# A change to a kernel

A Trainium2 kernel in raw Bass. Each change is traced through the code before it is run; then its result is given, and at the end why.

## The inputs

From the reference program:

~~~python
kernel_name = 'mk_prb_d2_jaxref_r8_e03c52'
~~~

The reference program's inputs, by name, type and shape:

~~~text
L0_attn_x: float32 [8, 512, 128]
L0_attn_W_q: float32 [128, 128]
L0_attn_W_dkv: float32 [128, 32]
L0_attn_W_uk: float32 [32, 128]
L0_attn_W_uv: float32 [32, 128]
L0_attn_W_o: float32 [128, 128]
L0_attn_ln_gamma: float32 [32]
L0_attn_ln_beta: float32 [32]
L0_ffn_Wg: float32 [128, 8]
L0_ffn_bg: float32 [8]
L0_ffn_W1: float32 [8, 128, 512]
L0_ffn_b1: float32 [8, 512]
L0_ffn_W2: float32 [8, 512, 128]
L0_ffn_b2: float32 [8, 128]
L1_attn_cons_vec: float32 [16]
L1_attn_Wq: float32 [128, 128]
L1_attn_bq: float32 [128]
L1_attn_Wk: float32 [128, 128]
L1_attn_bk: float32 [128]
L1_attn_Wv: float32 [128, 128]
L1_attn_bv: float32 [128]
L1_attn_cg_W: float32 [128, 16]
L1_attn_cg_b: float32 [16]
L1_attn_am_W: float32 [16, 16]
L1_attn_am_b: float32 [16]
L1_attn_ca_Win: float32 [128, 384]
L1_attn_ca_bin: float32 [384]
L1_attn_ca_Wout: float32 [128, 128]
L1_attn_ca_bout: float32 [128]
L1_attn_mc_Win: float32 [128, 384]
L1_attn_mc_bin: float32 [384]
L1_attn_mc_Wout: float32 [128, 128]
L1_attn_mc_bout: float32 [128]
L1_attn_Wo: float32 [128, 128]
L1_attn_bo: float32 [128]
L1_ffn_w1_w: float32 [512, 128]
L1_ffn_w1_s: float32 [512]
L1_ffn_w2_w: float32 [512, 128]
L1_ffn_w2_s: float32 [512]
L1_ffn_h1_w: float32 [512, 512]
L1_ffn_h1_s: float32 [512]
L1_ffn_h2_w: float32 [512, 512]
L1_ffn_h2_s: float32 [512]
L1_ffn_w3_w: float32 [128, 512]
L1_ffn_w3_s: float32 [128]
~~~

## The kernel

This version passes the check below. Parts that the changes do not touch are left out, as marked.

~~~python
from contextlib import ExitStack
from dataclasses import dataclass
import numpy as np
import concourse.bass as bass
from concourse import mybir
P = 128
F32 = mybir.dt.float32
F16 = mybir.dt.float16
BF16 = mybir.dt.bfloat16
ACT = mybir.ActivationFunctionType
ALU = mybir.AluOpType
AX = mybir.AxisListType
B, T, D = 8, 512, 128
NC = T // P
NH, HD = 16, 8
NG, GH = 4, 4
MH, MD = 4, 32
E, HC = 8, 4
LAT = 32
EPS = 1e-5
CAUSAL_W = 0.7
META_W = (0.9 - 0.8) / 0.2 * 0.3
WIDE = [("l0_q", 128), ("l0_qr", 128), ("l0_o", 128), ("l1_q", 128), ("l1_k", 128), ("l1_v", 128),
        ("cg", 128), ("l1_o", 128), ("ca_q", 128), ("ca_k", 128), ("ca_v", 128), ("ca_o", 128),
        ("mc_q", 128), ("mc_k", 128), ("mc_v", 128), ("mc_o", 128), ("dkv", LAT), ("gate", E)]
COLS = [("bq", 1), ("bk", 1), ("ca_bq", 1), ("ca_bk", 1), ("mc_bq", 1), ("mc_bk", 1),
# ... lines 27 to 33 left out
    at, out = 0, {}
# ... lines 35 to 38 left out
def constants():
    ident = np.eye(P, dtype=np.float32)
    q, k = np.arange(P)[:, None], np.arange(P)[None, :]
    mask = np.where(k > q, np.float32(-1e30), np.float32(0))
# ... lines 43 to 48 left out
    cos_rows = np.tile(np.concatenate([cos, cos]), (NH, 1))
    sin_rows = np.tile(np.concatenate([-sin, sin]), (NH, 1))
# ... lines 51 to 59 stand in the diff
    b: int
    gr: int
    start: int
# ... lines 63 to 101 stand in the diff
AT.update({("fb", o): 134 + 2 * o for o in range(HC)})
AT.update({("glu", o): 135 + 2 * o for o in range(HC)})
AT.update({("glu_low", o): 136 + 2 * o for o in range(HC)})
for n_, at_ in ((1, 143), (2, 157)):
    AT.update({(f"g{n_}", o): at_ + 2 * o for o in range(HC)})
# ... lines 107 to 126 stand in the diff
XNS = numbered(["x_norm", "x1_norm"])
XLS = numbered(["xl0", "xl1"])
OCS = numbered(["ca_mul", "mc_mul"])
ROPES = numbered(["q0_sum", "k0_sum"])
def build(nc, x_in, wide_in, lat_in, cols_in, rows_in, const_in, split_in, am_in, cons_in, b2_in, out):
    WIDE_AT, n_wide = places(WIDE)
    COLS_AT, n_cols = places(COLS)
    ROWS_AT, n_rows = places(ROWS)
# ... lines 135 to 165 stand in the diff
    for g in GROUPS:
        totals[g.n % 2] += 16 if g.main >= 0 else 16 * MH
        QMAX[g.n] = totals[g.n % 2]
    SENT, LOWS, sent, lows = {}, {}, [0, 0], [0, 0]
    for at, name, w, b, n in sorted((time(at, b), name, w, b, n) for at, name, w, n in SPLITS for b in range(B)):
# ... lines 171 to 175 left out
    ctx = ExitStack()
    with ctx:
        def sb(name, shape, dt=F32):
            return ctx.enter_context(nc.sbuf_tensor(name, shape, dt))
        wide = sb("wide", [P, n_wide])
        latw = sb("latw", [LAT, 3 * 128])
        cols = sb("cols", [P, n_cols])
        rows = sb("rows", [P, n_rows])
# ... lines 184 to 190 stand in the diff
        neghalf = sb("neghalf", [P, NC])
        mod_bias = sb("mod_bias", [P, 1])
        half_s1 = sb("half_s1", [P, HC])
        s12 = sb("s12", [P, HC])
        ca_bo7 = sb("ca_bo7", [P, 1])
        mc_bo15 = sb("mc_bo15", [P, 1])
        def W(name):
            a, b = WIDE_AT[name]
            return wide[:, a:b]
        def V(name, i=0, n=P):
            a, _ = COLS_AT[name]
            return cols[0:n, a + i:a + i + 1]
# ... lines 203 to 205 left out
        def C(name):
            a, b = CONST_AT[name]
            return const[:, a:b]
# ... lines 209 to 213 left out
        xT = sb("xT", [P, T])
        xT1 = sb("xT1", [P, T])
# ... lines 216 to 218 left out
        mv = sb("mv", [P, NC, 2])
        ve = sb("ve", [P, NC])
        rstd = sb("rstd", [P, NC])
        latn = sb("latn", [P, NC, LAT])
        latT = sb("latT", [LAT, T])
        r_a = sb("r_a", [P, T])
        r_b = sb("r_b", [P, T])
# ... lines 226 to 233 left out
        vc = sb("vc", [P, NC, D])
        negmax = sb("negmax", [P, 2, NC, GH], F16)
        mrow = sb("mrow", [GH, 2, T], F16)
        probs = sb("probs", [P, 2, GH, T])
        osb = sb("osb", [P, 2, T])
        rden = sb("rden", [P, NC, NH])
        onorm = sb("onorm", [P, NC, NH, HD])
        oT = sb("oT", [P, T])
# ... lines 242 to 248 stand in the diff
        h32 = sb("h32", [P, HC, T])
        hm = sb("hm", [P, 2, T])
        lg = sb("lg", [P, NC, E])
# ... lines 252 to 254 left out
        gates = sb("gates", [P, NC, E])
        cmp1 = r_a[:, 0:NC * E * E].rearrange("p (c e f) -> p c e f", e=E, f=E)
        cmp2 = r_b[:, 0:NC * E * E].rearrange("p (c e f) -> p c e f", e=E, f=E)
        am, cons = r_a[0:16, 128:256], r_a[0:16, 256:257]
# ... lines 259 to 261 left out
        psum = ctx.enter_context(nc.psum_tensor("banks", [P, 8, 512], F32))
        SCO, TRA, OUT, M, U, N = 0, 2, 4, 5, 6, 7
        SCALE = {True: float(HD) ** -0.5, False: float(MD) ** -0.5}
        sems = {}
        def sem(name):
            if name not in sems:
                sems[name] = ctx.enter_context(nc.semaphore(name))
            return sems[name]
        stage = probs[:, :, :, :].rearrange("p a g t -> p a (g t)")
        late = h32[:, :, :].rearrange("p h t -> p (h t)")
# ... lines 272 to 284 stand in the diff
            n = 3 * len(parts)
            j = 0
            for (a_hi, a_lo, b_hi, b_lo) in parts:
                for a, b in ((a_hi, b_hi), (a_hi, b_lo), (a_lo, b_hi)):
                    last = mm(bank, cols_, a, b, j == 0, j == n - 1)
                    j += 1
            return last
        def ch(c):
            return slice(c * P, (c + 1) * P)
# ... lines 294 to 297 left out
        def taken(engine, bank, name, b):
            engine.wait_ge(sem(f"{bank}_taken"), BANK[bank][name, b] + 1)
        def full(engine, bank, name, b):
            engine.wait_ge(sem(f"{bank}_full"), FULL[bank][name, b] + 1)
# ... lines 302 to 309 stand in the diff
                    c, pair = j // 2, j % 2
                    kw, _ = width(g, c)
                    if j == 0:
                        if main(g):
                            pe.wait_ge(sem(f"kq{g.gr}"), 32 * (g.main // NG + 1))
# ... lines 315 to 325 left out
                def max_rows(g):
                    pe.wait_ge(sem("max"), 16 * (g.n + 1))
                    own("m", "mrow", g.n)
                    for c in range(NC):
                        last = mm(M, ch(c), negmax[:, g.n % 2, c, :], ident16[:, :], True, True, rows_=slice(0, GH))
                    last.then_inc(sem("m_full"), 1)
                def trans(g, j):
                    c, pair = j // 2, j % 2
                    _, q0 = width(g, c)
                    if j == 0:
                        pe.wait_ge(sem(f"qmax{g.n % 2}"), QMAX[g.n])
                    for s in range(2):
                        h, tile = 2 * pair + s, 2 * (8 * g.n + j) + s
                        if tile >= 2:
                            pe.wait_ge(sem("exp"), tile - 1)
                        if main(g):
                            lhsT, rhs = kp[32 * h:32 * h + 32, g.gr, ch(c)], qs[32 * h:32 * h + 32, g.gr, q0:T]
                        else:
                            lhsT, rhs = kc[0:97, h, ch(c)], qc[0:97, h, q0:T]
                        mm(TRA + s, slice(q0, T), lhsT, rhs, True, True).then_inc(sem("trans"), 1)
# ... lines 346 to 349 left out
                        pe.wait_ge(sem("exp"), GH * (NC * g.n + c + 1))
# ... lines 351 to 373 left out
                        last = nc.tensor.transpose(psum[:, bank, ch(c)], xn[:, c, :], C("ident"))
# ... lines 375 to 381 left out
                def opening(G):
                    if (b := due(G, "xT0")) is not None:
                        pe.wait_ge(sem("xn"), XNS["x_norm", b] + 1)
                        own("u", "xT0", b)
                        transpose_x(U).then_inc(sem("u_full"), 1)
# ... lines 387 to 408 stand in the diff
                            own("n", name, b)
                            project(N, latw[:, 128 * k:128 * k + 128], latT[:, :]).then_inc(sem("n_full"), 1)
                    if (b := due(G, "v0a")) is not None:
                        own("m", "v0a", b)
                        for c in range(NC):
                            last = mm(M, slice(P * c, P * c + 96), latT[:, ch(c)], latw[:, 256:352], True, True)
                        last.then_inc(sem("m_full"), 1)
                    if (b := due(G, "v0b")) is not None:
                        own("m", "v0b", b)
# ... lines 418 to 423 stand in the diff
                    if i == 0:
                        pe.wait_ge(sem("xl"), XLS["xl0", b] + 1)
                    own("u", ("up", i), b)
                    three(U, slice(0, T), [(part(w_hi, "W1", i, P), part(w_lo, "W1", i, P), xh[:, 0, :], xl[:, 0, :])]) \
                        .then_inc(sem("u_full"), 1)
                def down(b, e, c):
                    if b == 0 and e == 0 and c == 0:
                        pe.wait_ge(sem("w_lo"), 4)
# ... lines 432 to 448 left out
                def heads(G):
# ... lines 450 to 456 left out
                                    last = nc.tensor.transpose(psum[:, M, ch(c)], osb[:, g.main % 2, ch(c)], C("ident"))
                                last.then_inc(sem("m_full"), 1)
                    for L in range(2):
                        if (b := due(G, f"back{L}")) is not None:
                            taken(pe, "m", (f"h{L}", NG - 1), b)
                            own("m", f"back{L}", b)
                            for c in range(NC):
                                last = nc.tensor.transpose(psum[:, M, ch(c)], onorm[:, c, :, :].rearrange("p h d -> p (h d)"),
# ... lines 465 to 482 stand in the diff
                        own("n", "xT1", b)
                        transpose_x(N).then_inc(sem("n_full"), 1)
# ... lines 485 to 497 left out
                        pe.wait_ge(sem("w_lo"), NW)
# ... lines 499 to 502 left out
                        .then_inc(sem("u_full"), 1)
# ... lines 504 to 513 left out
                        last.then_inc(sem("u_full"), 1)
# ... lines 515 to 534 left out
                                last.then_inc(sem("m_full"), 1)
                def mixing(G):
# ... lines 537 to 540 left out
                            project(M, W(f"{name}_o"), oc[:, :]).then_inc(sem("m_full"), 1)
                    for name, w in (("mcq", "mc_q"), ("mck", "mc_k")):
                        if (b := due(G, name)) is not None:
                            taken(pe, "m", "back1", b)
                            own("m", name, b)
                            project(M, W(w), ctxT[:, :]).then_inc(sem("m_full"), 1)
                    if (b := due(G, "mcv")) is not None:
                        own("m", "mcv", b)
                        values(M, ctxT, W("mc_v")).then_inc(sem("m_full"), 1)
                    if (b := due(G, "wo1")) is not None:
# ... lines 551 to 569 stand in the diff
                    between(G)
# ... lines 571 to 573 left out
            def _(dve):
# ... lines 575 to 595 left out
                def max_out(g):
                    full(dve, "m", "mrow", g.n)
                    if g.n >= 2:
                        dve.wait_ge(sem(f"qmax{g.n % 2}"), QMAX[g.n - 2])
                    v.tensor_copy(mrow[:, g.n % 2, :], psum[0:GH, M, :]).then_inc(sem("m_taken"), 1)
                def norm_stats(src):
                    for c in range(NC):
                        ins = v.bn_stats(stats[:, c, :], src(c))
                    link(ins)
                    for c in range(NC):
                        ins = v.bn_aggr(mv[:, c, :], stats[:, c, :])
                    link(ins)
                    v.tensor_scalar(ve[:, :], mv[:, :, 1], EPS, None, ALU.add).then_inc(sem("ve"), 1)
# ... lines 609 to 636 left out
                                        op=ALU.subtract).then_inc(sem("lg"), 1)
# ... lines 638 to 644 left out
                        .then_inc(sem("gates"), 1)
                def opening(G):
                    if (b := due(G, "x_stat")) is not None:
                        dve.wait_ge(sem("x_in"), 16 * (b + 1))
                        norm_stats(lambda c: xs[:, b % 4, c, :])
                    if (b := due(G, "x_norm")) is not None:
# ... lines 651 to 663 stand in the diff
                        if b >= 3:
# ... lines 665 to 700 left out
                                                op=ALU.mult).then_inc(sem("m_taken"), 1)
# ... lines 702 to 705 left out
                        v.tensor_tensor(out=xf, in0=xf, in1=psum[:, M, :], op=ALU.add).then_inc(sem("m_taken"), 1)
# ... lines 707 to 713 left out
                        dve.wait_ge(sem("mod"), b + 1)
# ... lines 715 to 723 left out
                            .then_inc(sem("m_taken"), 1)
# ... lines 725 to 751 left out
                                dve.wait_ge(sem("gelu"), 2 * b + n)
# ... lines 753 to 758 left out
                            .then_inc(sem("m_taken"), 1)
                def mixing(G):
# ... lines 761 to 775 left out
                                               op0=ALU.mult, op1=ALU.add).then_inc(sem("m_taken"), 1)
# ... lines 777 to 780 left out
                            .then_inc(sem("m_taken"), 1)
                    if (b := due(G, "ctx2")) is not None:
                        taken(dve, "m", "mc_o", b)
                        v.scalar_tensor_tensor(out=ctxT[:, :], in0=ctxT[:, :], scalar=1.0 - META_W, in1=r_b[:, :],
                                               op0=ALU.mult, op1=ALU.add).then_inc(sem("ctx2"), 1)
                    if (b := due(G, "wo1_out")) is not None:
                        full(dve, "m", "wo1", b)
# ... lines 788 to 825 stand in the diff
            @block.scalar
            def _(act):
                a = nc.scalar
                def exp_unit(g, j):
                    c, pair = j // 2, j % 2
                    _, q0 = width(g, c)
                    kk = NC * g.n + c
                    if pair == 0:
# ... lines 834 to 840 stand in the diff
                                     ACT.Exp, scale=SCALE[main(g)]).then_inc(sem("exp"), 1)
# ... lines 842 to 858 left out
                def opening(G):
# ... lines 860 to 868 left out
                        act.wait_ge(sem("lg"), b + 1)
# ... lines 870 to 875 left out
                        ins.then_inc(sem("m_taken"), 1)
                    if (b := due(G, "v0b_out")) is not None:
                        full(act, "m", "v0b", b)
                        for c in range(NC):
                            ins = a.activation(vp[:, c, 12:16, 0:HD], psum[:, M, 32 * c:32 * c + 32].rearrange("p (h d) -> p h d", d=HD),
                                               ACT.Copy)
                        ins.then_inc(sem("m_taken"), 1)
                def experts(G):
# ... lines 884 to 889 stand in the diff
                            if hc == 0 and e >= 2:
                                full(act, "n", ("down", e - 2, 0), b)
# ... lines 892 to 894 left out
                            a.activation(h_hi[:, (e + 1) % 2, hc, :], psum[:, U, :], ACT.Relu, bias=V("b1", i)) \
                                .then_inc(sem("u_taken"), 1)
# ... lines 897 to 903 stand in the diff
                    if (b := due(G, "xT1_out")) is not None:
                        full(act, "n", "xT1", b)
                        a.activation(xT1[:, :], psum[:, N, :], ACT.Copy)
                        a.activation(xh[:, 1, :], psum[:, N, :], ACT.Copy).then_inc(sem("n_taken"), 1)
# ... lines 908 to 925 left out
                            a.activation(h32[:, :, :], h32[:, :, :], ACT.Gelu).then_inc(sem("gelu"), 1)
                def mixing(G):
                    if (b := due(G, "ca_o_out")) is not None:
# ... lines 929 to 931 left out
                        a.activation(mixa[:, :], psum[:, M, :], ACT.Identity, scale=CAUSAL_W, bias=ca_bo7[:, :]) \
                            .then_inc(sem("m_taken"), 1)
                    for name, w, bias in (("mcq", 0, "mc_bq"), ("mck", 1, "mc_bk")):
                        if (b := due(G, f"{name}_out")) is not None:
                            take_projection(b, name, "m", M, w, bias)
                    if (b := due(G, "mc_o_out")) is not None:
# ... lines 938 to 959 stand in the diff
                zero = pool.to_reg(0.0)
                p_ = nc.gpsimd
# ... lines 962 to 967 left out
                    pool.wait_ge(sem("exp"), GH * (NC * g.n + c + 1))
# ... lines 969 to 1003 left out
                        p_.tensor_scalar(g_t[:, :], g_t[:, :], 0.5, 0.5, ALU.mult, ALU.add).then_inc(sem("mod"), 1)
# ... lines 1005 to 1012 left out
                def ffn(G):
# ... lines 1014 to 1022 left out
                                         in1=R("bo").unsqueeze(1).broadcast_to([P, NC, D]), op=ALU.add).then_inc(sem("x_bo"), 1)
                    if (b := due(G, "f3_add")) is not None:
# ... lines 1025 to 1027 left out
                        p_.tensor_tensor(out=xf, in0=xf, in1=r_a[:, :], op=ALU.add).then_inc(sem("x_ffn"), 1)
                def mixing(G):
                    for kind in ("ca", "mc"):
                        if (b := due(G, f"{kind}_mul")) is not None:
                            g = MAIN[kind, b, 0]
# ... lines 1033 to 1046 stand in the diff
                    experts(G)
                    splits(G)
# ... lines 1049 to 1051 left out
            def _(sp):
# ... lines 1053 to 1075 left out
                        sp.wait_ge(sem("trans"), 16 * (MAINS[g.main - NG].n + 1))
# ... lines 1077 to 1089 left out
                        sp.wait_ge(sem("trans"), 16 * (MIXES[g.mix - 1].n + 1))
# ... lines 1091 to 1095 left out
                def load_x(b):
                    if b:
                        sp.wait_ge(sem("x_in"), 16 * b)
                    if b >= 4:
                        sp.wait_ge(sem("stored"), 16 * (b - 3))
# ... lines 1101 to 1126 stand in the diff
                            send_q(b, L, f"q{L}")
                        if (b := due(G, f"k{L}_send")) is not None:
# ... lines 1129 to 1138 left out
                    if (b := due(G, "store")) is not None:
                        taken(sp, "m", "wo1", b)
# ... lines 1141 to 1148 stand in the diff
    import numpy as _np
    import concourse.bacc as _bacc
# ... lines 1151 to 1156 left out
    ca, mc = a["L1_attn_ca_Win"], a["L1_attn_mc_Win"]
    cab, mcb = a["L1_attn_ca_bin"], a["L1_attn_mc_bin"]
    wide = _np.concatenate([
        a["L0_attn_W_q"], swapped(a["L0_attn_W_q"]), a["L0_attn_W_o"], a["L1_attn_Wq"], a["L1_attn_Wk"], a["L1_attn_Wv"],
        _np.repeat(a["L1_attn_cg_W"], HD, axis=1), a["L1_attn_Wo"], ca, a["L1_attn_ca_Wout"], mc, a["L1_attn_mc_Wout"],
        a["L0_attn_W_dkv"], a["L0_ffn_Wg"]], axis=1)
    latw = _np.concatenate([a["L0_attn_W_uk"], swapped(a["L0_attn_W_uk"]), a["L0_attn_W_uv"]], axis=1)
# ... lines 1164 to 1169 left out
    cols = _np.concatenate([
        column(a["L1_attn_bq"]), column(a["L1_attn_bk"]), column(cab[:128]), column(cab[128:256]),
        column(mcb[:128]), column(mcb[128:256]), column(a["L1_attn_ca_bout"]), column(a["L1_attn_mc_bout"]),
        column(_np.repeat(a["L1_attn_cg_b"], HD)), column(_np.repeat(a["L1_attn_am_b"], HD)),
        padded(a["L0_attn_ln_gamma"]), padded(a["L0_attn_ln_beta"]), column(a["L0_ffn_b1"]),
        column(a["L1_ffn_w1_s"]), column(a["L1_ffn_w2_s"]), column(a["L1_ffn_h1_s"]), column(a["L1_ffn_h2_s"])], axis=1)
# ... lines 1176 to 1178 left out
    split = _np.concatenate([
        a["L0_ffn_W1"].transpose(1, 0, 2).reshape(128, -1), chunks(a["L0_ffn_W2"].reshape(-1, 128)),
        a["L1_ffn_w1_w"].T, a["L1_ffn_w2_w"].T, chunks(a["L1_ffn_h1_w"].T), chunks(a["L1_ffn_h2_w"].T),
        chunks(a["L1_ffn_w3_w"].T)], axis=1)
# ... lines 1183 to 1193 left out
~~~

## The check

Each version is built for the chip and then run in the instruction-level simulator with its race detector on. The run must end, and the outputs must be finite and agree with the reference within bounds. A version can fail by a data race, a semaphore race, a deadlock, NaN or inf, wrong values, a read of memory that it has not written, or a refusal by the build. The simulator fills memory that was never written with NaN and refuses most reads of bytes that still belong to an earlier tile.

## Change 1, to the kernel above

~~~diff
--- before.py
+++ after.py
@@ -51,9 +51,11 @@
     return np.ascontiguousarray(np.concatenate([ident, mask, tri, cos_rows, sin_rows], axis=1), dtype=np.float32)
 S = 80
 LAG = 15
-PLAN = [("a0", 0, 0, 0), ("a0", 0, 1, 8), ("a0", 0, 2, 16), ("a0", 0, 3, 24), ("ca", 1, 0, 32), ("a1", 1, 0, 40),
-        ("a1", 1, 1, 48), ("a1", 1, 2, 56), ("mc", 2, 0, 64), ("a1", 1, 3, 72)]
+LG = LAT + E
+PLAN = [("a0", "front", 8 * gr, gr) for gr in range(NG)] + [("ca", "ca", 112, 0)]
+PLAN += [("a1", "mid", at, gr) for gr, at in enumerate((120, 128, 136))] + [("a1", "last", 152, NG - 1), ("mc", "tail", 224, 0)]
 A1_AT = (120, 128, 136, 152)
+MOVE = {"front": {}, "prep": {0: 13}, "ca": {-1: -22}, "mid": {-1: -22}, "last": {-1: -30}, "ffn": {-1: -24}, "tail": {-2: -13, -1: -50}}
 @dataclass
 class Group:
     kind: str
@@ -63,39 +65,41 @@
     n: int
     main: int
     mix: int
+def moved(stage, b):
+    return S * b + MOVE[stage].get(b, MOVE[stage].get(b - B, 0))
 def groups_in_order():
+    every = sorted((at + moved(stage, b), kind, b, gr) for kind, stage, at, gr in PLAN for b in range(B))
     out, mains, mixes = [], 0, 0
-    for p in range(B + 2):
-        for kind, back, gr, at in PLAN:
-            if not 0 <= p - back < B:
-                continue
-            main = kind in ("a0", "a1")
-            out.append(Group(kind, p - back, gr, S * p + at, len(out), mains if main else -1, -1 if main else mixes))
-            mains, mixes = mains + main, mixes + (not main)
+    for start, kind, b, gr in every:
+        main = kind in ("a0", "a1")
+        out.append(Group(kind, b, gr, start, len(out), mains if main else -1, -1 if main else mixes))
+        mains, mixes = mains + main, mixes + (not main)
     return out
 AT = {"x_load": -56, "x_stat": -48, "x_root": -47, "x_norm": -46, "xT0": -39, "xT0_out": -38, "xl0": -37, "lat": -37,
       "lat_stat": -36, "lat_root": -35, "lat_norm": -34, "latT": -33, "latT_out": -32, "q0": -34, "q0_out": -33,
       "q0r": -32, "q0r_out": -31, "q0_sum": -30, "q0_send": -27, "k0": -19, "k0_out": -18, "k0r": -17, "k0r_out": -16,
       "k0_sum": -15, "k0_send": -12, "rank0": -2, "rank1": 0, "rank2": 2, "gex": 4, "gates": 6,
       "v0a": 4, "v0a_out": 5, "v0b": 30, "v0b_out": 31, "gT": 36, "gT_out": 37,
-      "back0": 52, "back0_out": 53, "wo0": 54, "wo0_out": 55, "x1_stat": 63, "x1_root": 64, "x1_norm": 66,
+      "back0": 53, "back0_out": 54, "wo0": 55, "wo0_out": 56, "x1_stat": 63, "x1_root": 64, "x1_norm": 66,
       "xT1": 69, "xT1_out": 70, "xl1": 71, "cg": 71, "cg_out": 72, "mod": 73, "q1": 73, "q1_out": 74, "q1_low": 75,
       "q1_send": 76, "k1": 75, "k1_out": 76, "k1_low": 77, "k1_send": 78, "caq": 77, "caq_out": 78, "caq_low": 79,
-      "caq_send": 80, "cak": 79, "cak_out": 80, "cak_low": 81, "cak_send": 82, "ca_spread": 90, "cav": 108, "cav_out": 109,
-      "v1": 129, "v1_out": 131, "bo": 100,
+      "caq_send": 80, "cak": 79, "cak_out": 80, "cak_low": 81, "cak_send": 82, "ca_spread": 106, "cav": 108, "cav_out": 109,
+      "v1": 129, "v1_out": 130, "bo": 100,
       "ca_div": 137, "ca_mul": 141, "ca_o": 142, "ca_o_out": 143,
       "gelu1": 152, "gelu2": 166, "f3": 171, "f3_out": 173, "f3_add": 174,
-      "back1": 180, "ctx": 182, "mcq": 204, "mcq_out": 205, "mcq_low": 206, "mcq_send": 208, "mck": 206, "mck_out": 207,
+      "back1": 181, "ctx": 182, "mcq": 204, "mcq_out": 205, "mcq_low": 206, "mcq_send": 208, "mck": 206, "mck_out": 207,
       "mck_low": 208, "mck_send": 209, "mc_spread": 215, "mcv": 220, "mcv_out": 221,
-      "mc_div": 249, "mc_mul": 253, "mc_o": 254, "mc_o_out": 255, "ctx2": 256, "wo1": 259, "wo1_out": 260, "store": 261}
+      "mc_div": 249, "mc_mul": 253, "mc_o": 254, "mc_o_out": 255, "ctx2": 256, "wo1": 257, "wo1_out": 258, "store": 259}
 AT.update({("spread0", g): (-10, -9, -1, 15)[g] for g in range(NG)})
-AT.update({("spread1", g): (104, 112, 120, 128)[g] for g in range(NG)})
-AT.update({("h0", g): 26 + 8 * g for g in range(NG)})
-AT.update({("h0_out", g): 27 + 8 * g for g in range(NG)})
-AT.update({("h1", g): A1_AT[g] + 26 for g in range(NG)})
-AT.update({("h1_out", g): A1_AT[g] + 27 for g in range(NG)})
+AT.update({("spread1", g): A1_AT[g] - 8 for g in range(NG)})
+AT.update({("h0", g): 27 + 8 * g for g in range(NG)})
+AT.update({("h0_out", g): 28 + 8 * g for g in range(NG)})
+AT.update({("h1", g): A1_AT[g] + 27 for g in range(NG)})
+AT.update({("h1_out", g): A1_AT[g] + 28 for g in range(NG)})
 AT.update({("up", i): 9 + i for i in range(E * HC)})
 AT.update({("down", e, c): 14 + 4 * e + (0, 1, 1, 2)[c] for e in range(E) for c in range(NC)})
+AT.update({("split", n): (-9, -7, 1, 4, 12, 22, 32)[n] for n in range(7)})
+AT.update({("load", n): (4, 14, 24)[n - 4] for n in range(4, 7)})
 AT.update({("add", e): 17 + 4 * e for e in range(E)})
 AT.update({("fa", o): 133 + 2 * o for o in range(HC)})
 AT.update({("silu", o): 134 + 2 * o for o in range(HC)})
@@ -107,20 +111,37 @@
     AT.update({(f"hid{n_}", o): at_ + 2 * o + 2 for o in range(HC)})
     AT.update({(f"gelu{n_}_hi", o): at_ + 10 + o // 2 for o in range(HC)})
     AT.update({(f"gelu{n_}_low", o): at_ + 11 + o // 2 for o in range(HC)})
+STAGE = {name: "front" for name in AT}
+for name_ in AT:
+    head = name_ if isinstance(name_, str) else name_[0]
+    if head.split("_")[0] in ("x1", "xT1", "xl1", "cg", "mod", "q1", "k1", "caq", "cak") and not head.startswith("ca_"):
+        STAGE[name_] = "prep"
+    elif head.split("_")[0] in ("ca", "cav"):
+        STAGE[name_] = "ca"
+    elif head.split("_")[0] in ("v1", "bo"):
+        STAGE[name_] = "mid"
+    elif head in ("spread1", "h1", "h1_out"):
+        STAGE[name_] = "last" if name_[1] == NG - 1 else "mid"
+    elif head in ("back1", "ctx"):
+        STAGE[name_] = "last"
+    elif head.split("_")[0] in ("fa", "fb", "silu", "glu", "gelu1", "gelu2", "g1", "g2", "hid1", "hid2", "f3"):
+        STAGE[name_] = "ffn"
+    elif head.split("_")[0] in ("mcq", "mck", "mcv", "mc", "ctx2", "wo1", "store"):
+        STAGE[name_] = "tail"
 def time(name, b):
-    return AT[name] + S * b
+    return AT[name] + moved(STAGE[name], b)
 def numbered(names, more=()):
     every = sorted([(time(name, b), i, name, b) for i, name in enumerate(names) for b in range(B)]
-                   + [(at, -1, name, b) for at, name, b in more])
+                   + [(at, i, name, b) for at, i, name, b in more], key=lambda e: e[:2])
     return {(name, b): n for n, (_, _, name, b) in enumerate(every)}
 DUE = {(time(name, b), name): b for name in AT for b in range(B)}
 def due(G, name):
     return DUE.get((G, name))
-M_USES = ([("h0", g) for g in range(NG)] + [("h1", g) for g in range(NG)]
-          + ["v0a", "v0b", "gT", "back0", "wo0", "cav", "ca_o", "back1", "f3", "mcq", "mck", "mcv", "mc_o", "wo1"])
-U_USES = (["xT0", "lat", "latT", "v1"] + [("up", i) for i in range(E * HC)] + [("fa", o) for o in range(HC)]
-          + [("fb", o) for o in range(HC)] + [("g1", o) for o in range(HC)] + [("g2", o) for o in range(HC)])
-N_USES = ["q0", "q0r", "k0", "k0r", "xT1", "cg", "q1", "k1", "caq", "cak"] + [("down", e, 0) for e in range(E)]
+M_USES = (["v0a", "v0b", "wo0", "gT", "f3"] + [(f"h{L}", g) for g in range(NG) for L in range(2)]
+          + ["back0", "back1", "cav", "ca_o", "mc_o", "mcq", "mck", "mcv", "wo1"])
+U_USES = (["latT"] + [("up", i) for i in range(E * HC)] + [(name, o) for o in range(HC) for name in ("fa", "fb", "g1", "g2")]
+          + ["xT0", "lat", "v1"])
+N_USES = ["k0", "k0r"] + [("down", e, 0) for e in range(E)] + ["q0", "q0r", "xT1", "cg", "q1", "k1", "caq", "cak"]
 SPLITS = [("q0_sum", "q0", 0, 32), ("k0_sum", "k0", 1, 32), ("q1_out", "q1", 0, 32), ("k1_out", "k1", 1, 32),
           ("caq_out", "caq", 0, 16), ("cak_out", "cak", 1, 16), ("mcq_out", "mcq", 0, 16), ("mck_out", "mck", 1, 16)]
 NORMS = numbered(["x_stat", "lat_stat", "x1_stat"])
@@ -135,31 +156,20 @@
     CONST_AT, n_const = places(CONST)
     SPLIT_AT, n_split = places(SPLIT)
     GROUPS = groups_in_order()
-    FIRST_G, LAST_G = AT["x_load"] - 1, S * (B - 1) + AT["store"] + 1
+    FIRST_G, LAST_G = time("x_load", 0) - 1, time("store", B - 1) + 1
+    SETUP = time("xT0", 0) + 1
     UNIT = {g.start + j: (g, j) for g in GROUPS for j in range(8)}
-    HOLES = {time(f"gelu{n}", b) + k for n in (1, 2) for b in range(B) for k in range(2)}
-    TRANS, VALUE = {}, {}
-    at, held, spaced = FIRST_G, 0, FIRST_G
-    for g in GROUPS:
-        for j in range(8):
-            c = j // 2
-            older = VALUE.get((g.n, c - 2) if c > 1 else (g.n - 1, NC + c - 2), FIRST_G)
-            want = max(g.start + j + LAG, older + j % 2)
-            while at < want or at in HOLES or held == 2:
-                at, held = at + 1, 0
-            TRANS.setdefault(at, []).append((g, j))
-            held += 1
-            if j % 2:
-                spaced = max(at + 2, spaced + 1)
-                VALUE[g.n, c] = spaced
-    VALUE_AT = {VALUE[g.n, c]: (g, c) for g in GROUPS for c in range(NC)}
+    TRANS = {at + LAG: unit for at, unit in UNIT.items()}
+    VALUE = {(g.n, c): g.start + 2 * c + LAG + 3 for g in GROUPS for c in range(NC)}
+    VALUE_AT = {at: (GROUPS[n], c) for (n, c), at in VALUE.items()}
     COPY_AT = {VALUE[g.n, NC - 1] + 1: g for g in GROUPS}
+    assert len(UNIT) == 8 * len(GROUPS)
     MAIN = {(g.kind, g.b, g.gr): g for g in GROUPS}
     MAINS = [g for g in GROUPS if g.main >= 0]
     MIXES = [g for g in GROUPS if g.mix >= 0]
-    MBANK = numbered(M_USES, [(g.start + 9, "mrow", g.n) for g in GROUPS])
+    MBANK = numbered(M_USES, [(g.start + 10, 2.5, "mrow", g.n) for g in GROUPS])
     UBANK = numbered(U_USES)
-    NBANK = numbered(N_USES, [(VALUE[g.n, 0], "den", g.n) for g in MIXES])
+    NBANK = numbered(N_USES, [(VALUE[g.n, 0], 1.5, "den", g.n) for g in MIXES])
     BANK = {"m": MBANK, "u": UBANK, "n": NBANK}
     FULL = {"m": MBANK, "u": UBANK, "n": numbered(N_USES)}
     QMAX, totals = {}, [0, 0]
@@ -184,7 +194,7 @@
         const = sb("const", [P, n_const])
         w_hi = sb("w_hi", [P, n_split], F16)
         w_lo = sb("w_lo", [P, n_split], F16)
-        b2 = sb("b2", [E, 128])
+        b2 = sb("b2", [NC * E, T])
         ident16 = sb("ident16", [P, P], F16)
         mask_row = sb("mask_row", [P, T], BF16)
         ones = sb("ones", [P, 32])
@@ -242,7 +252,7 @@
         oc = sb("oc", [P, T])
         ctxT = sb("ctxT", [P, T])
         mixa = sb("mixa", [P, T])
-        gT = sb("gT", [E, T])
+        gT = sb("gT", [NC * E, P])
         g_t = sb("g_t", [P, T])
         h_hi = sb("h_hi", [P, 2, HC, T], F16)
         h_lo = sb("h_lo", [P, 2, HC, T], F16)
@@ -272,13 +282,11 @@
         CH = GH * T
         LOADS = [(at, min(CH, n_split - at)) for at in range(0, n_split, CH)]
         NW = len(LOADS)
+        other = h_hi[:, :, :, :].rearrange("p a h t -> p (a h t)").bitcast(F32)
+        HOME = [stage[:, 0, :], stage[:, 1, :], late, other, late, late, late]
         EARLY = 4
-        SPLIT_SLOT = {0: -8, 1: -6, 2: -2, 3: 2}
-        SPLIT_SLOT.update({n: 50 + 6 * (n - EARLY) for n in range(EARLY, NW)})
-        LOAD_SLOT = {2: -7, 3: -5}
-        LOAD_SLOT.update({n: 46 + 6 * (n - EARLY) for n in range(EARLY, NW)})
         def staged(n):
-            return stage[:, n % 2, 0:LOADS[n][1]] if n < EARLY else late[:, 0:LOADS[n][1]]
+            return HOME[n][:, 0:LOADS[n][1]]
         def mm(bank, cols_, lhsT, rhs, start, stop, rows_=slice(0, P)):
             return nc.tensor.matmul(psum[rows_, bank, cols_], lhsT, rhs, start=start, stop=stop)
         def three(bank, cols_, parts):
@@ -302,8 +310,11 @@
         with nc.Block() as block:
             @block.tensor
             def _(pe):
+                used = {"m": 0, "u": 0, "n": 0}
                 def own(bank, name, b):
                     n = BANK[bank][name, b]
+                    assert n == used[bank], (bank, name, b)
+                    used[bank] += 1
                     if n:
                         pe.wait_ge(sem(f"{bank}_taken"), n)
                 def score(g, j):
@@ -387,22 +398,16 @@
                     if (b := due(G, "lat")) is not None:
                         own("u", "lat", b)
                         taken(pe, "u", "xT0", b)
+                        first, _ = WIDE_AT["dkv"]
                         for c in range(NC):
-                            mm(U, slice(LAT * c, LAT * c + LAT), xT[:, ch(c)], W("dkv"), True, True)
-                        for c in range(NC):
-                            last = mm(U, slice(P + E * c, P + E * c + E), xT[:, ch(c)], W("gate"), True, True)
-                        last.then_inc(sem("u_full"), 1)
-                    if (b := due(G, "latT")) is not None:
-                        own("u", "latT", b)
-                        taken(pe, "u", "lat", b)
-                        for c in range(NC):
-                            last = nc.tensor.transpose(psum[0:LAT, U, ch(c)], latn[:, c, :], C("ident"))
+                            last = mm(U, slice(LG * c, LG * c + LG), xT[:, ch(c)], wide[:, first:first + LG], True, True)
                         last.then_inc(sem("u_full"), 1)
                     for name, w in (("q0", "l0_q"), ("q0r", "l0_qr")):
                         if (b := due(G, name)) is not None:
                             taken(pe, "u", "xT0", b)
                             own("n", name, b)
                             project(N, W(w), xT[:, :]).then_inc(sem("n_full"), 1)
+                def few_rows(G):
                     for k, name in enumerate(("k0", "k0r")):
                         if (b := due(G, name)) is not None:
                             taken(pe, "u", "latT", b)
@@ -418,6 +423,26 @@
                         for c in range(NC):
                             last = mm(M, slice(32 * c, 32 * c + 32), latT[:, ch(c)], latw[:, 352:384], True, True)
                         last.then_inc(sem("m_full"), 1)
+                    if (b := due(G, "wo0")) is not None:
+                        if b == 0:
+                            pe.wait_ge(sem("b2_in"), NC * 16)
+                        taken(pe, "m", "gT", b)
+                        own("m", "wo0", b)
+                        mm(M, slice(0, T), gT[:, :], b2[:, :], True, False)
+                def few_cols(G):
+                    if (u := UNIT.get(G - 10)) is not None and u[1] == 0:
+                        max_rows(u[0])
+                    if (b := due(G, "latT")) is not None:
+                        own("u", "latT", b)
+                        taken(pe, "u", "lat", b)
+                        for c in range(NC):
+                            last = nc.tensor.transpose(psum[0:LAT, U, ch(c)], latn[:, c, :], C("ident"))
+                        last.then_inc(sem("u_full"), 1)
+                    if (b := due(G, "gT")) is not None:
+                        pe.wait_ge(sem("gates"), b + 1)
+                        own("m", "gT", b)
+                        nc.tensor.transpose(psum[0:NC * E, M, 0:P], gates[:, :, :].rearrange("p c e -> p (c e)"), C("ident")) \
+                            .then_inc(sem("m_full"), 1)
                 def up(b, i):
                     if b == 0 and i == 0:
                         pe.wait_ge(sem("w_lo"), 2)
@@ -465,18 +490,10 @@
                                                            C("ident"))
                             last.then_inc(sem("m_full"), 1)
                 def between(G):
-                    if (b := due(G, "gT")) is not None:
-                        pe.wait_ge(sem("gates"), b + 1)
-                        own("m", "gT", b)
-                        for c in range(NC):
-                            last = nc.tensor.transpose(psum[0:E, M, ch(c)], gates[:, c, :], C("ident"))
-                        last.then_inc(sem("m_full"), 1)
                     if (b := due(G, "wo0")) is not None:
                         taken(pe, "m", "back0", b)
-                        own("m", "wo0", b)
                         for c in range(NC):
-                            mm(M, ch(c), oT[:, ch(c)], W("l0_o"), True, False)
-                            last = mm(M, ch(c), gT[:, ch(c)], b2[:, :], False, True)
+                            last = mm(M, ch(c), oT[:, ch(c)], W("l0_o"), False, c == NC - 1)
                         last.then_inc(sem("m_full"), 1)
                     if (b := due(G, "xT1")) is not None:
                         pe.wait_ge(sem("xn"), XNS["x1_norm", b] + 1)
@@ -551,19 +568,22 @@
                         pe.wait_ge(sem("ctx2"), b + 1)
                         own("m", "wo1", b)
                         values(M, ctxT, W("l1_o")).then_inc(sem("m_full"), 1)
-                pe.wait_ge(sem("s_in"), 8 * 16)
-                nc.tensor.matmul(psum[:, 0, 0:1], am, cons, start=True, stop=True).then_inc(sem("s_am"), 1)
-                pe.wait_ge(sem("s_set"), 3)
+                pe.wait_ge(sem("s_const"), 16)
                 for G in range(FIRST_G, LAST_G):
+                    if G == SETUP:
+                        pe.wait_ge(sem("s_in"), 6 * 16)
+                        nc.tensor.matmul(psum[:, 0, 0:1], am, cons, start=True, stop=True).then_inc(sem("s_am"), 1)
+                    if G == GROUPS[0].start:
+                        pe.wait_ge(sem("s_set"), 3)
                     if G in UNIT:
                         score(*UNIT[G])
-                    for u in TRANS.get(G, ()):
-                        trans(*u)
+                    if G in TRANS:
+                        trans(*TRANS[G])
+                    few_rows(G)
                     if G in VALUE_AT:
                         value(*VALUE_AT[G])
+                    few_cols(G)
                     experts(G)
-                    if (u := UNIT.get(G - 9)) is not None and u[1] == 0:
-                        max_rows(u[0])
                     ffn(G, 0)
                     heads(G)
                     opening(G)
@@ -651,13 +671,13 @@
                         normalise(b, "x")
                     if (b := due(G, "lat_stat")) is not None:
                         full(dve, "u", "lat", b)
-                        v.tensor_tensor(out=lg[:, :, :], in0=psum[:, U, P:P + NC * E].rearrange("p (c e) -> p c e", e=E),
+                        v.tensor_tensor(out=lg[:, :, :], in0=psum[:, U, 0:NC * LG].rearrange("p (c e) -> p c e", e=LG)[:, :, LAT:LG],
                                         in1=R("bg").unsqueeze(1).broadcast_to([P, NC, E]), op=ALU.add)
-                        norm_stats(lambda c: psum[:, U, LAT * c:LAT * c + LAT])
+                        norm_stats(lambda c: psum[:, U, LG * c:LG * c + LAT])
                     if (b := due(G, "lat_norm")) is not None:
                         dve.wait_ge(sem("rstd"), NORMS["lat_stat", b] + 1)
                         for c in range(NC):
-                            ins = v.tensor_scalar(latn[:, c, :], psum[:, U, LAT * c:LAT * c + LAT], mv[:, c, 0:1],
+                            ins = v.tensor_scalar(latn[:, c, :], psum[:, U, LG * c:LG * c + LAT], mv[:, c, 0:1],
                                                   rstd[:, c:c + 1], ALU.subtract, ALU.mult)
                         ins.then_inc(sem("u_taken"), 1)
                     if (b := due(G, "q0_out")) is not None:
@@ -788,38 +808,42 @@
                         dve.wait_ge(sem("x_ffn"), b + 1)
                         xf = xs[:, b % 4, :, :].rearrange("p c d -> p (c d)")
                         v.tensor_tensor(out=xf, in0=xf, in1=psum[:, M, :], op=ALU.add).then_inc(sem("m_taken"), 1)
+                def set_up():
+                    dve.wait_ge(sem("s_in"), 6 * 16)
+                    dve.wait_ge(sem("s_const"), 16)
+                    nc.vector.tensor_copy(ident16[:, :], C("ident"))
+                    nc.vector.memset(mask_row[:, 0:T - P], 0.0)
+                    nc.vector.tensor_copy(mask_row[:, T - P:T], C("mask"))
+                    nc.vector.tensor_scalar(ca_bo7[:, :], V("ca_bo"), CAUSAL_W, None, ALU.mult)
+                    nc.vector.tensor_scalar(half_s1[:, :], cols[:, COLS_AT["s1"][0]:COLS_AT["s1"][1]], 0.5, None, ALU.mult)
+                    nc.vector.scalar_tensor_tensor(out=s12[:, :], in0=cols[:, COLS_AT["s1"][0]:COLS_AT["s1"][1]], scalar=0.5,
+                                                   in1=cols[:, COLS_AT["s2"][0]:COLS_AT["s2"][1]], op0=ALU.mult, op1=ALU.mult)
+                    nc.vector.tensor_scalar(mc_bo15[:, :], V("mc_bo"), META_W, None, ALU.mult)
+                    nc.vector.tensor_tensor(out=r_a[:, 0:1], in0=V("cg_b"), in1=V("am_b"), op=ALU.add).then_inc(sem("s_set"), 1)
+                    dve.wait_ge(sem("s_set"), 1)
+                    dve.wait_ge(sem("s_am"), 1)
+                    nc.vector.tensor_tensor(out=r_b[:, 0:1], in0=psum[:, 0, 0:1], in1=r_a[:, 0:1], op=ALU.add).then_inc(sem("s_set"), 1)
+                    dve.wait_ge(sem("s_set"), 2)
+                    nc.vector.tensor_scalar(mod_bias[:, :], r_b[:, 0:1], 0.5, None, ALU.mult).then_inc(sem("s_set"), 1)
                 nc.vector.memset(ones[:, :], 1.0)
                 nc.vector.memset(neghalf[:, :], -0.5).then_inc(sem("s_half"), 1)
                 nc.vector.memset(kc, 1.0).then_inc(sem("s_one"), 1)
-                dve.wait_ge(sem("s_in"), 8 * 16)
-                nc.vector.tensor_copy(ident16[:, :], C("ident"))
-                nc.vector.memset(mask_row[:, 0:T - P], 0.0)
-                nc.vector.tensor_copy(mask_row[:, T - P:T], C("mask"))
-                nc.vector.tensor_scalar(ca_bo7[:, :], V("ca_bo"), CAUSAL_W, None, ALU.mult)
-                nc.vector.tensor_scalar(half_s1[:, :], cols[:, COLS_AT["s1"][0]:COLS_AT["s1"][1]], 0.5, None, ALU.mult)
-                nc.vector.scalar_tensor_tensor(out=s12[:, :], in0=cols[:, COLS_AT["s1"][0]:COLS_AT["s1"][1]], scalar=0.5,
-                                               in1=cols[:, COLS_AT["s2"][0]:COLS_AT["s2"][1]], op0=ALU.mult, op1=ALU.mult)
-                nc.vector.tensor_scalar(mc_bo15[:, :], V("mc_bo"), META_W, None, ALU.mult)
-                nc.vector.tensor_tensor(out=r_a[:, 0:1], in0=V("cg_b"), in1=V("am_b"), op=ALU.add).then_inc(sem("s_set"), 1)
-                dve.wait_ge(sem("s_set"), 1)
-                dve.wait_ge(sem("s_am"), 1)
-                nc.vector.tensor_tensor(out=r_b[:, 0:1], in0=psum[:, 0, 0:1], in1=r_a[:, 0:1], op=ALU.add).then_inc(sem("s_set"), 1)
-                dve.wait_ge(sem("s_set"), 2)
-                nc.vector.tensor_scalar(mod_bias[:, :], r_b[:, 0:1], 0.5, None, ALU.mult).then_inc(sem("s_set"), 1)
                 for G in range(FIRST_G, LAST_G):
+                    if G == SETUP:
+                        set_up()
                     ffn_first(G)
                     if G in UNIT:
                         reduce_unit(*UNIT[G])
-                    if (u := UNIT.get(G - 9)) is not None and u[1] == 0:
-                        max_out(u[0])
                     heads(G)
                     experts(G)
                     opening(G)
                     between(G)
                     ffn(G)
                     mixing(G)
+                    if (u := UNIT.get(G - 10)) is not None and u[1] == 0:
+                        max_out(u[0])
                     for n, (a, w) in enumerate(LOADS):
-                        if G == SPLIT_SLOT[n]:
+                        if G == time(("split", n), 0):
                             dve.wait_ge(sem("w_hi"), n + 1)
                             v.tensor_tensor(out=w_lo[:, a:a + w], in0=staged(n), in1=w_hi[:, a:a + w],
                                             op=ALU.subtract).then_inc(sem("w_lo"), 1)
@@ -834,7 +858,7 @@
                         if kk >= 2:
                             act.wait_ge(sem("pv"), kk - 1)
                         elif kk == 0:
-                            act.wait_ge(sem("w_lo"), EARLY)
+                            act.wait_ge(sem("w_lo"), 2)
                     for s in range(2):
                         act.wait_ge(sem("trans"), 2 * (8 * g.n + j) + s + 1)
                         a.activation(probs[:, c % 2, 2 * pair + s, q0:T], psum[:, TRA + s, q0:T],
@@ -884,6 +908,8 @@
                     for i in range(E * HC):
                         if (b := due(G, ("up", i))) is not None:
                             e, hc = i // HC, i % HC
+                            if b == 0 and i == 0:
+                                act.wait_ge(sem("w_lo"), EARLY)
                             full(act, "u", ("up", i), b)
                             if b or i >= 2:
                                 act.wait_ge(sem("h_lo"), E * HC * b + i - 1)
@@ -897,7 +923,7 @@
                 def between(G):
                     if (b := due(G, "gT_out")) is not None:
                         full(act, "m", "gT", b)
-                        a.activation(gT[:, :], psum[0:E, M, :], ACT.Copy).then_inc(sem("m_taken"), 1)
+                        a.activation(gT[:, :], psum[0:NC * E, M, 0:P], ACT.Copy).then_inc(sem("m_taken"), 1)
                     if (b := due(G, "back0_out")) is not None:
                         full(act, "m", "back0", b)
                         a.activation(oT[:, :], psum[:, M, :], ACT.Copy).then_inc(sem("m_taken"), 1)
@@ -938,22 +964,26 @@
                         full(act, "m", "mc_o", b)
                         a.activation(r_b[:, :], psum[:, M, :], ACT.Identity, scale=META_W, bias=mc_bo15[:, :]) \
                             .then_inc(sem("m_taken"), 1)
-                act.wait_ge(sem("s_set"), 3)
-                act.wait_ge(sem("s_zero"), 3)
+                act.wait_ge(sem("s_half"), 1)
+                a.activation(rden[:, 0, 0:4], neghalf[:, :], ACT.Exp)
+                act.wait_ge(sem("s_zero"), 4)
                 for G in range(FIRST_G, LAST_G):
+                    if G == SETUP + 1:
+                        act.wait_ge(sem("s_in"), 6 * 16)
+                        act.wait_ge(sem("s_set"), 3)
                     gelu(G)
                     if G in COPY_AT:
                         out_copy(COPY_AT[G])
-                    for u in TRANS.get(G, ()):
-                        exp_unit(*u)
+                    if G in TRANS:
+                        exp_unit(*TRANS[G])
                     experts(G)
                     ffn(G)
                     opening(G)
                     between(G)
                     mixing(G)
                     for n, (at, w) in enumerate(LOADS):
-                        if G == SPLIT_SLOT[n]:
-                            act.wait_ge(sem(f"staged{n % 2}"), 16 * (n // 2 + 1))
+                        if G == time(("split", n), 0):
+                            act.wait_ge(sem(f"staged{n}"), 16)
                             a.activation(w_hi[:, at:at + w], staged(n), ACT.Copy).then_inc(sem("w_hi"), 1)
             @block.gpsimd
             def _(pool):
@@ -1033,14 +1063,17 @@
                             taken(pool, "n", "den", g.n)
                             pool.wait_ge(sem("out_taken"), g.n + 1)
                             p_.tensor_tensor(out=oc[:, :], in0=oc[:, :], in1=r_b[:, :], op=ALU.mult).then_inc(sem("oc"), 1)
+                p_.memset(b2[:, :], 0.0).then_inc(sem("s_zero"), 1)
                 p_.memset(kp[:, :, :], 0.0).then_inc(sem("s_zero"), 1)
                 p_.memset(vp[:, :, :, :], 0.0).then_inc(sem("s_zero"), 1)
-                pool.wait_ge(sem("s_zero"), 2)
+                pool.wait_ge(sem("s_zero"), 3)
                 p_.memset(vp[:, :, :, HD:HD + 1], 1.0).then_inc(sem("s_zero"), 1)
                 pool.wait_ge(sem("s_half"), 1)
-                pool.wait_ge(sem("s_in"), 8 * 16)
                 for G in range(FIRST_G, LAST_G):
-                    for g, j in TRANS.get(G, ()):
+                    if G == SETUP:
+                        pool.wait_ge(sem("s_in"), 6 * 16)
+                    if G in TRANS:
+                        g, j = TRANS[G]
                         if g.kind == "a0" and j % 2 == 1:
                             causal(g, j // 2)
                     norms(G)
@@ -1101,26 +1134,27 @@
                     sp.dma_start(xs[:, b % 4, :, :], x_in[b].rearrange("(c p) d -> p c d", p=P)).then_inc(sem("x_in"), 16)
                 def load_w(n):
                     a, w = LOADS[n]
-                    if n > EARLY:
-                        sp.wait_ge(sem("w_lo"), n)
-                    elif 2 <= n < EARLY:
-                        sp.wait_ge(sem("w_lo"), n - 1)
-                    sp.dma_start(staged(n), split_in[:, a:a + w]).then_inc(sem(f"staged{n % 2}"), 16)
+                    if n >= EARLY:
+                        sp.wait_ge(sem("w_lo"), 3 if n == EARLY else n)
+                    sp.dma_start(staged(n), split_in[:, a:a + w]).then_inc(sem(f"staged{n}"), 16)
                 load_x(0)
-                for dst, src in ((const[:, :], const_in), (wide[:, :], wide_in), (cols[:, :], cols_in), (latw[:, :], lat_in),
-                                 (b2[:, :], b2_in), (am, am_in), (cons, cons_in)):
+                sp.dma_start(const[:, :], const_in).then_inc(sem("s_const"), 16)
+                for dst, src in ((wide[:, :], wide_in), (cols[:, :], cols_in), (latw[:, :], lat_in),
+                                 (am, am_in), (cons, cons_in)):
                     sp.dma_start(dst, src).then_inc(sem("s_in"), 16)
                 sp.dma_start(rows[:, :], rows_in.broadcast_to([P, n_rows])).then_inc(sem("s_in"), 16)
-                load_w(0)
-                load_w(1)
+                for n in range(EARLY):
+                    load_w(n)
                 sp.wait_ge(sem("s_one"), 1)
-                sp.wait_ge(sem("s_zero"), 1)
+                sp.wait_ge(sem("s_zero"), 2)
+                for c in range(NC):
+                    sp.dma_start(b2[E * c:E * c + E, ch(c)], b2_in).then_inc(sem("b2_in"), 16)
                 for L in range(2):
                     sp.dma_start(relk[L, :, 3, :], kc[:, 0, :]).then_inc(sem("planes"), 16)
                     sp.dma_start(relq[L, :, 3, :], kp[:, 0, :]).then_inc(sem("planes"), 16)
                 sp.wait_ge(sem("planes"), 64)
                 for G in range(FIRST_G, LAST_G):
-                    if (u := UNIT.get(G - 10)) is not None and u[1] == 0:
+                    if (u := UNIT.get(G - 11)) is not None and u[1] == 0:
                         max_row(u[0])
                     for L in range(2):
                         if (b := due(G, f"q{L}_send")) is not None:
@@ -1141,8 +1175,8 @@
                         sp.dma_start(out[b].rearrange("(c p) d -> p c d", p=P), xs[:, b % 4, :, :]).then_inc(sem("stored"), 16)
                     if (b := due(G, "x_load")) is not None and b:
                         load_x(b)
-                    for n, at in LOAD_SLOT.items():
-                        if G == at:
+                    for n in range(EARLY, NW):
+                        if G == time(("load", n), 0):
                             load_w(n)
                 sp.wait_ge(sem("stored"), 16 * B)
 def kernel(**inputs):
~~~

### Trace

1. Inventory, in diff order.
- PLAN, MOVE, `moved`, `groups_in_order`: group starts and per-stage shifts.
- AT, STAGE, DUE: slot times, plus new `split` and `load` keys.
- `numbered`, M_USES, U_USES, N_USES: ordinals of the m, u and n banks.
- SETUP, TRANS, VALUE: unit slots.
- `b2` [32,512] and `gT` [32,128]; `other`, HOME: staging homes.
- PE: `own` assertion; `lat` on 40-wide strips; `few_rows`, `few_cols`; `wo0` split in two.
- DVE: `lg` reads, `set_up`, `max_out` moved.
- ACT: early Exp, w_lo waits, `staged{n}`.
- Pool: `b2` memset and `s_zero` counts.
- SP: `s_const`, `s_in` 6, four `b2_in` DMAs, `load_w`, max_row at G - 11.

2. Do the groups overlap? Modulo 80, units start at 0, 8, 16, 24 (a0), 32 (ca), 40, 48, 56 (a1), 64 (mc), 72 (a1), eight slots each. For b=7, relative to 560: ca 112-22=90, mid 98, 106, 114, last 122, tail 174. For b=6 the mc lies at 224-13-80=131. The last group ends at 129, so 131 is free. `assert len(UNIT) == 8 * len(GROUPS)` has what it needs.

3. Does reuse of `kp` still follow MAINS? The order stays a0 0..3, a1 0..3, so `MAINS[g.main - NG]` has the same gr. Spread0 of gr1 is at -9, that is 71, after a1 gr1's last trans 48+7+15=70; gr2 79 after 78; gr3 95 after 94. Mixes: ca_spread 26 after mc's 86-80=6; mc_spread 55 after 54. At b=7 ca_spread sits at 84 while the older mc's trans ends at 86. SP then blocks for two slots on `trans`. The qmax that PE needs next is for the group at 72, sent at 83, so that wait does not close a cycle in the printed lines.

4. Could the M bank be taken out of order? Modulo 80 the uses are h1(2) 3, v0a 4, mrow 10, f3 11, mc_o 14, wo1 17, mrow 18, h1(3) 19, back1 21, mrow 26, h0 27, cav 28, v0b 30, mrow 34, h0 35, gT 36, mrow 42, h0 43, mcq 44, mck 46, mrow 50, h0 51, back0 53, wo0 55. Slots are distinct except at shifted ends, where the index (2.5 for mrow, between wo0 and gT) copies PE's issue order few_rows, few_cols, ffn, heads. The `own` assertion would stop any mismatch at build.

5. Can max_rows at 18 deadlock with wo1_out at 18? PE at `few_cols(18)` waits for `m_taken` of wo1, which DVE raises in `mixing(18)`, after its `experts(18)`. If DVE's experts(18) needed PE's experts(18), a cycle would exist. The DVE expert lines that pick the slot are left out. ACT's relu of an up is at the up's own slot and waits at most on `h_lo` of older ups. The printed lines show no cycle, so a small doubt remains. Likewise v0a at 4 waits for h1_out at 4, which DVE does in heads, after a reduce whose score PE issued first.

6. Does the new wo0 sum correctly? `gates` [128, c*8+e] is transposed into `psum[0:32, M, 0:128]`, and ACT copies it to `gT` [32,128]. `b2[E*c:E*c+E, ch(c)]` is block diagonal, so out[p, 128c+d] = sum over e of gates[p,c,e]*b2[e,d]. It runs with start=True over all 512 columns; four `oT` matmuls follow with start=False. The Trainium skill's PSUM page says that bits set by the first are accumulated onto by later matmuls without `first_mm`, and that `last_mm` has no observable effect, so the stop only on c=3 does no harm there. Nothing else owns M between few_rows(55) and between(55), since the next ordinal must wait for `m_taken`.

7. Are b2's off-diagonal zeros written first? Pool memsets b2 (s_zero 1), kp (2), vp (3). SP waits for 2 before the b2 DMAs. These two writes lie first in Pool's queue, which the Trainium skill calls FIFO, and each increment is attached to its instruction. PE waits for `b2_in` 64, the full sum of four DMAs. Pool waits for 3 before the ones column, and ACT for 4. Closed by those counts.

8. Is the 40-wide `lat` read matched? WIDE ends with ("dkv", 32), ("gate", 8), hence adjacent. Strips occupy columns 0..159. DVE reads gates at [LAT:LG] of each strip and latents at `LG * c`. They agree.

9. Staging. Each load takes at most CH = 2048 columns; `other` is 4096 F16 seen as 2048 F32, `late` is 4*512. HOME has seven entries. Loads 0..3 go to stage 0, stage 1, h32 and h_hi, all unused before. Load 4 reuses h32 after `w_lo` 3 (split 2 done), loads 5 and 6 after 5 and 6. probs' first Exp waits for `w_lo` 2; h_hi's first Relu waits for `w_lo` 4, whose split is at 4 against up at 9. Slots: load 4 at 4, split at 12; 14/22; 24/32; h32's ffn use begins near 133. Per-load semaphores avoid two in-flight DMAs on one. No overwrite is left.

10. Do the delayed set-up waits uncover a read? s_in now has wide, cols, latw, am, cons, rows: 6. Before SETUP (-38) PE does only xT0 at -39, with `ident` covered by s_const. DVE does x_stat and x_norm on xs. Pool's root uses `neghalf`, covered by s_half. ACT does xT0_out at -38, ahead of its wait at -37; its lines are left out, but it takes xT out of the bank. PE's `am` matmul precedes DVE's s_am wait; `ident16` and `mask_row` are covered by `s_set` 3 at slot 0.

11. The early Exp writes `rden[:, 0, 0:4]` from `neghalf` [128,4] after s_half: shapes agree, and DVE's later rden writes follow ACT exps through PE. b2 grows 1536 bytes per partition, gT shrinks 1536: no net space.

12. Shared stats buffers: x 32-34, lat 44-46, x1 63-66, for b=0 x1 76-79; no overlap, and NORMS is sorted by the same times.

13. Weighing: no certain fault. The riskiest new access is wo0's early bias matmul onto M, closed by `own("m", "wo0", b)` and the later `taken(pe, "m", "back0", b)`. The residual risk is a slot-order cycle such as step 5's. The forecast is a pass.

Verdict before the run: it passes the check (chance of passing: 80 in 100).

### Result

The version failed with a data race.

~~~text
RaceCondition: Single-core race (core 0)
READ(vc) without proper synchronization with prior op WRITE(vc) which is DVE instruction #2911, but this READ is only synchronized with DVE instructions through #2910.
Prior Instruction I-19968 : DVE TensorTensor wait:S[m_full]>=227 out=[dt.float32@vc_set:[[512, 128], [1, 512]]] in=[dt.float32@banks_set+2560:[[4096, 128], [1, 512]], dt.float32@rows_set+128:[[648, 128], [0, 4], [1, 128]]] op=AluOpType.add  update:S[m_taken]++1
Current Instruction I-13857 :  PE Matmult wait:S[exp]>=1152 out=[dt.float32@banks_set+2048:[[4096, 32], [1, 512]]] in=[dt.float32@probs_set+2048:[[4096, 128], [1, 512]], dt.float32@vc_set+384:[[512, 128], [1, 32]]] start_tensor_calc=False stop_tensor_calc=True tile_size=(128, 32) tile_position=(0, 0) 
~~~

## Trying a fix

The write takes bank M (offset 2560) behind `m_full` 227. Thirty-two M uses per batch make 256, and 29 fall after slot 646, so ordinal 226 is `cav` of b=7. The read waits for `exp` 1152, which is group 71, c=3: `mc` of b=5, started at 624, valued at 648. The "ca" shift of -22 puts `cav` at 646 and `cav_out` at 647, one slot before that last read of `vc`. Slot 110 for every batch would meet `v0b`, so only b=7 should move: matmul at 648, behind `value`. The same slip lies in `ctxT`: `ctx` of b=7, likely its writer, stands at 712, yet `ctx2` and `wo1` of b=6 use `ctxT` at 723 and 724. `back1` and `ctx` must follow 724, and the b=7 tail must follow them.

~~~diff
--- before.py
+++ after.py
@@ -56,5 +56,6 @@
 PLAN += [("a1", "mid", at, gr) for gr, at in enumerate((120, 128, 136))] + [("a1", "last", 152, NG - 1), ("mc", "tail", 224, 0)]
 A1_AT = (120, 128, 136, 152)
-MOVE = {"front": {}, "prep": {0: 13}, "ca": {-1: -22}, "mid": {-1: -22}, "last": {-1: -30}, "ffn": {-1: -24}, "tail": {-2: -13, -1: -50}}
+MOVE = {"front": {}, "prep": {0: 13}, "ca": {-1: -22}, "cav": {-1: -20}, "mid": {-1: -22}, "last": {-1: -30}, "ctx": {-1: -15},
+        "ffn": {-1: -24}, "tail": {-2: -13, -1: -35}}
 @dataclass
 class Group:
@@ -117,5 +118,7 @@
     if head.split("_")[0] in ("x1", "xT1", "xl1", "cg", "mod", "q1", "k1", "caq", "cak") and not head.startswith("ca_"):
         STAGE[name_] = "prep"
-    elif head.split("_")[0] in ("ca", "cav"):
+    elif head.split("_")[0] == "cav":
+        STAGE[name_] = "cav"
+    elif head.split("_")[0] == "ca":
         STAGE[name_] = "ca"
     elif head.split("_")[0] in ("v1", "bo"):
@@ -124,5 +127,5 @@
         STAGE[name_] = "last" if name_[1] == NG - 1 else "mid"
     elif head in ("back1", "ctx"):
-        STAGE[name_] = "last"
+        STAGE[name_] = "ctx"
     elif head.split("_")[0] in ("fa", "fb", "silu", "glu", "gelu1", "gelu2", "g1", "g2", "hid1", "hid2", "f3"):
         STAGE[name_] = "ffn"
~~~

`cav` of b=7 now issues at 648 behind the last `vc` read, and its `m_full` carries that order to DVE; f3 at 651 still follows. `back1` and `ctx` go to 726 and 727, after `wo1` of b=6 at 724 and its output at 725. The tail moves by the same 15 slots, its group to 749, where nothing else starts. Bank ordinals are recomputed and slots stay distinct. The remaining risk is another buffer reused in the shortened end, behind left-out lines. Chance of passing: 69 in 100.

The patched version passed the check.

The run confirms the cure of the `vc` race; the version was not run on a chip. The later `back1`, `ctx` and tail were not tested apart. The lines that issue `cav` are left out; the printed `few_rows` does not hold it, which fits a place behind `value` in slot 648. The `ctxT` part guesses at a left-out writer; it moves the tail of batch 7 by 15 slots. "only b=7 should move" is too strong: 112, modulo 80 slot 32, is free of M uses too. "slots stay distinct" is false: batch 7's h1(2) and group 78's mrow share 701.

## Why change 1 failed

A semaphore count orders a write after another engine's read only if the counted instruction is that read or stands behind it. The Trainium skill says that matmuls complete in program order, so `m_full` covers only what PE issued before `cav`. Before change 1 no batch was shifted, so `cav` was not pulled towards mc's reads. The chip could be harmed too (not run): its engines synchronise only through semaphores, so mc could multiply by ca's values.

The trace in hindsight. No step visited `vc`. Step 3 came closest. It saw that "At b=7 ca_spread sits at 84 while the older mc's trans ends at 86", closed that by SP's wait on `trans`, and stopped at the q and k planes. The values of the same two groups have no such wait.

The printed code gave the answer: in steady state mc's last value read is at 88 and cav at 108, a margin of 20 slots by change 1's own `VALUE` formula, and a shift of -22 is larger. Step 4 placed cav at 28 modulo 80 and stopped there; for batch 7 it stands at 86 relative to 560, before 88.

Step 4's list is also incomplete: it omits mrow at 58, 66, 74 and 2, mcv 60, ca_o 62, h1(0) 67 and h1(1) 75. Those steady slots are still distinct. Step 5's "waits at most on `h_lo` of older ups" is incomplete too: the printed relu code also waits on `full(act, "n", ("down", e - 2, 0), b)`, and for the very first up on `w_lo`. In step 13 "no certain fault" was wrong, and neither risk that it named was the one that failed.

`ctxT` deserved the same comparison: `ctx` of batch 7 stood at 712, before `ctx2` and `wo1` of batch 6 at 723 and 724. Its likely writer is left out, and no run showed a fault there, so the patched version's pass does not settle whether that move was needed.

To carry over. When a static schedule shifts the stages of single batches, compare each stage's shift with the slack between the last read and the next write of every reused buffer that no wait of its own guards, `vc` here, at the shifted end batches; bank ordinals do not guard such a buffer.
